# A change to a kernel

A Trainium2 kernel in Tile for eight cores. Each change is traced through the code before it is run; then its result is given, and at the end why.

## The inputs

From the reference program:

~~~python
kernel_name = 'mk_xattn_ffn_d1_seqx_r8_5ba744'
~~~

The reference program's inputs, by name, type and shape, before any split over the cores:

~~~text
x: bfloat16 [16, 256, 128]
ctx_768: bfloat16 [16, 1601, 96]
L0_xattn_Wq: bfloat16 [128, 1024]
L0_xattn_Wk: bfloat16 [96, 1024]
L0_xattn_Wv: bfloat16 [96, 1024]
L0_xattn_Wo: bfloat16 [1024, 128]
L0_xattn_bo: bfloat16 [128]
L0_ffn_router_weight: bfloat16 [32, 128]
L0_ffn_router_bias: bfloat16 [32]
L0_ffn_gate_w: bfloat16 [32, 64, 128]
L0_ffn_up_w: bfloat16 [32, 64, 128]
L0_ffn_down_w: bfloat16 [32, 128, 64]
L0_ffn_shared_gate_w: bfloat16 [128, 128]
L0_ffn_shared_up_w: bfloat16 [128, 128]
L0_ffn_shared_down_w: bfloat16 [128, 128]
~~~

## The kernel

This version passes the check below.

~~~python
from contextlib import ExitStack
from concourse import bass, mybir
from concourse.bass import MemoryType
from concourse.kernels.custom_comms.mesh import tile_mesh_allgather_device
F32 = mybir.dt.float32
F16 = mybir.dt.float16
BF16 = mybir.dt.bfloat16
ALU = mybir.AluOpType
ACTF = mybir.ActivationFunctionType
ENG = mybir.EngineType
PSUM = MemoryType.PSUM
NK = 1601
NT = 13
TAIL = NK - 12 * 128
SHIFT = 64.0
NV = 13
def input_shard_spec():
    s = ("core_a", "core_b", "hbm")
    return {"x": (s, None, None), "ctx_768": (s, None, None)}
class Background:
    def __init__(self):
        self.reset()
    def reset(self):
        self.step = 0
        self.queue = []
        self.pe = self.dve = self.act = 0
        self.credit = 140
        self.forced = False
        self.done = 0
    def add(self, name, gen, due):
        at = next((k for k, i in enumerate(self.queue) if i[3] > due), len(self.queue))
        self.queue.insert(at, [name, gen, self.step, due])
    def run_one(self, item):
        try:
            pe, dve, wait = next(item[1])
            item[2] = self.step + wait
            self.pe -= pe
            self.dve -= dve
        except StopIteration:
            self.queue.remove(item)
    def fill(self, pe, dve):
        self.pe = min(self.pe + pe, pe)
        self.dve = min(self.dve + dve, dve)
        self.act = min(self.act + self.credit, self.credit)
        while self.pe > 0 and self.dve > 0:
            item = next((i for i in self.queue if i[2] <= self.step), None)
            if item is None:
                return
            self.run_one(item)
    def finish(self, name=None):
        while True:
            last = next((i for i in self.queue if i[0] == name), None)
            if not self.queue or (name and last is None):
                return
            self.forced = True
            self.run_one(next(i for i in self.queue if i is last or not name or not i[0].startswith("post")))
            self.forced = False
def kernel(tc, ins, outs):
    nc = tc.nc
    out = outs[0]
    x_d, ctx_d = ins["x"], ins["ctx_768"]
    with ExitStack() as es:
        cp = es.enter_context(tc.tile_pool(name="const", bufs=1))
        wp = es.enter_context(tc.tile_pool(name="work", bufs=3))
        kp = es.enter_context(tc.tile_pool(name="kt", bufs=NV))
        pp = es.enter_context(tc.tile_pool(name="pt", bufs=4))
        dp = es.enter_context(tc.tile_pool(name="dr", bufs=1, space=MemoryType.DRAM))
        ps_s = es.enter_context(tc.tile_pool(name="ps_s", bufs=3, space=PSUM))
        ps_a = es.enter_context(tc.tile_pool(name="ps_a", bufs=2, space=PSUM))
        ps_m = es.enter_context(tc.tile_pool(name="ps_m", bufs=3, space=PSUM))
        es.enter_context(tc.manual_schedule(engines={ENG.PE, ENG.Activation, ENG.DVE, ENG.Pool}))
        vcopy, acopy = nc.vector.tensor_copy, nc.scalar.copy
        def mm_tile(shape, dt=F32):
            return ps_m.tile(shape, dt, tag="mm", name="mm")
        x_sb = cp.tile([128, 4, 128], BF16, name="x_sb")
        ctx_sb = cp.tile([128, 2, NT, 96], BF16, name="ctx_sb")
        wqT = cp.tile([128, 8, 128], BF16, name="wqT")
        wkT = cp.tile([128, 8, 96], BF16, name="wkT")
        wv_sb = cp.tile([96, 1024], BF16, name="wv_sb")
        wo_sb = cp.tile([128, 8, 128], BF16, name="wo_sb")
        bo_sb = cp.tile([128, 128], BF16, name="bo_sb")
        rb_sb = cp.tile([128, 32], BF16, name="rb_sb")
        rwT_sb = cp.tile([128, 1, 32], BF16, name="rwT_sb")
        gT = cp.tile([128, 17, 128], BF16, name="gT")
        uT = cp.tile([128, 17, 128], BF16, name="uT")
        dT = cp.tile([128, 17, 128], BF16, name="dT")
        d_sb = cp.tile([128, 17, 128], BF16, name="d_sb")
        ld = nc.sync.dma_start
        xv = [x_d[0, :, :].rearrange("(p j) h -> p j h", p=128), x_d[1, :, :].rearrange("(j p) h -> p j h", p=128)]
        cv = [ctx_d[b, 0:1536, :].rearrange("(p j) c -> p j c", p=128) for b in range(2)]
        ldt = nc.sync.dma_start_transpose
        ld(out=x_sb[:, 0:2, :], in_=xv[0])
        ld(out=ctx_sb[:, 0, 0:4, :], in_=cv[0][:, 0:4, :])
        ldt(out=wkT[:, 0:4, :], in_=ins["L0_xattn_Wk"][:, 0:512])
        ldt(out=wqT[:, 0:4, :], in_=ins["L0_xattn_Wq"][:, 0:512])
        ld(out=wv_sb[:], in_=ins["L0_xattn_Wv"][:, :])
        ld(out=ctx_sb[:, 0, 4:12, :], in_=cv[0][:, 4:12, :])
        ld(out=ctx_sb[0:TAIL, 0, 12, :], in_=ctx_d[0, 1536:NK, :])
        ldt(out=wkT[:, 4:8, :], in_=ins["L0_xattn_Wk"][:, 512:1024])
        ldt(out=wqT[:, 4:8, :], in_=ins["L0_xattn_Wq"][:, 512:1024])
        ld(out=x_sb[:, 2:4, :], in_=xv[1])
        ld(out=ctx_sb[:, 1, 0:12, :], in_=cv[1])
        ld(out=ctx_sb[0:TAIL, 1, 12, :], in_=ctx_d[1, 1536:NK, :])
        ldt(out=rwT_sb[:], in_=ins["L0_ffn_router_weight"][:, :])
        ld(out=bo_sb[:], in_=ins["L0_xattn_bo"][:].partition_broadcast(128))
        ld(out=rb_sb[:], in_=ins["L0_ffn_router_bias"][:].partition_broadcast(128))
        ld(out=wo_sb[:], in_=ins["L0_xattn_Wo"][:, :].rearrange("(c p) d -> p c d", p=128))
        ld(out=d_sb[:, 0:16, :].rearrange("p c (k i) -> p (c k) i", k=2),
           in_=ins["L0_ffn_down_w"][:, :, :].rearrange("e h i -> h e i"))
        ld(out=d_sb[:, 16, :], in_=ins["L0_ffn_shared_down_w"][:, :])
        for w, (routed, shared) in ((gT, ("gate_w", "shared_gate_w")), (uT, ("up_w", "shared_up_w"))):
            ldt(out=w[:, 0:16, :].rearrange("h c i -> h (c i)").unsqueeze(1),
                in_=ins["L0_ffn_" + routed][:, :, :].rearrange("e i h -> (e i) h"))
            ldt(out=w[:, 16:17, :], in_=ins["L0_ffn_" + shared][:, :])
        ldt(out=dT[:], in_=d_sb[:].rearrange("h c i -> h (c i)"))
        idb = cp.tile([128, 128], BF16, name="idb")
        idh = cp.tile([128, 128], F16, name="idh")
        idf = cp.tile([128, 128], F32, name="idf")
        warm = cp.tile([128, 512], BF16, name="warm")
        nc.vector.memset(warm[:], 0.0)
        nc.gpsimd.memset(idf[:], 0.0)
        nc.gpsimd.affine_select(out=idf[:], in_=idf[:], compare_op=ALU.not_equal, fill=1.0, base=0,
                                pattern=[[-1, 128]], channel_multiplier=1)
        nhalf = cp.tile([128, 4], F32, name="nhalf")
        nc.gpsimd.memset(nhalf[:], -0.5)
        vcopy(out=idb[:], in_=idf[:])
        vcopy(out=idh[:], in_=idf[:])
        def pe_warm(n, cols=512):
            w = ps_a.tile([128, 512], F32, name="acc", tag="acc")
            for _ in range(n):
                nc.tensor.matmul(w[:, 0:cols], warm[:, 0:128], warm[:, 0:cols], start=True, stop=True)
        pe_warm(6)
        def ln_stats(src, mv, t):
            st = wp.tile([128, 6], F32, name="st", tag="st")
            nc.vector.bn_stats(out=st[:], in_=src)
            nc.vector.bn_aggr(out=mv[:, t, :], in_=st[:])
        def ln_rstd(mv, rs, t0, t1):
            nc.vector.tensor_scalar(out=rs[:, t0:t1], in0=mv[:, t0:t1, 1], scalar1=1e-5, scalar2=None, op0=ALU.add)
            nc.gpsimd.tensor_tensor(out=rs[:, t0:t1], in0=rs[:, t0:t1], in1=nhalf[:, t0:t1], op=ALU.pow)
        def ln_apply(dst, src, mv, rs, t):
            nc.vector.tensor_scalar(out=dst, in0=src, scalar1=mv[:, t, 0:1], scalar2=rs[:, t:t + 1],
                                    op0=ALU.subtract, op1=ALU.mult)
        xn = cp.tile([128, 4, 128], F16, name="xn")
        xnT = cp.tile([128, 512], F16, name="xnT")
        mva = cp.tile([128, 4, 2], F32, name="mva")
        rsa = cp.tile([128, 4], F32, name="rsa")
        def ln1_stats(b):
            for t in (2 * b, 2 * b + 1):
                ln_stats(x_sb[:, t, :], mva, t)
            ln_rstd(mva, rsa, 2 * b, 2 * b + 2)
        def ln1_apply(b):
            for t in (2 * b, 2 * b + 1):
                ln_apply(xn[:, t, :], x_sb[:, t, :], mva, rsa, t)
        def ln1_tr(b, eng):
            pt = mm_tile([128, 256], F16)
            for i in range(2):
                nc.tensor.transpose(pt[:, i * 128:(i + 1) * 128], xn[:, 2 * b + i, :], idh[:])
            eng(out=xnT[:, b * 256:(b + 1) * 256], in_=pt[:])
        ctxT = cp.tile([97, 2, NK], BF16, name="ctxT")
        QP = cp.tile([97, 2, 16, 256], F16, name="QP")
        nc.gpsimd.memset(ctxT[96:97, 0, :], SHIFT)
        nc.gpsimd.memset(QP[96:97, 0, 0:2, :], 0.0)
        def ctx_transpose(b, j0, j1, eng):
            pt = mm_tile([96, 1024], BF16)
            for j in range(j0, j1):
                n = 128 if j < 12 else TAIL
                nc.tensor.transpose(pt[:, (j - j0) * 128:(j - j0) * 128 + n], ctx_sb[0:n, b, j, :],
                                    idb[0:n, 0:n])
            n = min(NK, j1 * 128) - j0 * 128
            eng(out=ctxT[0:96, b, j0 * 128:j0 * 128 + n], in_=pt[:, 0:n])
        Am = cp.tile([128, 16, 96], F16, name="Am")
        def a_mm(p0, p1, e1, e2):
            n = p1 - p0
            ms = [mm_tile([128, 4, 96]) for _ in range(2)]
            for p in range(p0, p1):
                for sd in range(2):
                    o = sd * 64
                    nc.tensor.matmul(ms[sd][:, p - p0, :], wqT[o:o + 64, p, :], wkT[o:o + 64, p, :],
                                     start=True, stop=True)
            av = Am[:].rearrange("c (p s) d -> c p s d", s=2)
            for sd, e in enumerate((e1, e2)):
                e(out=av[:, p0:p1, sd, :], in_=ms[sd][:, 0:n, :])
        def q_proj(b, p):
            if (b, p) == (0, 0):
                for i, eng in enumerate((acopy, vcopy)):
                    m = mm_tile([96, 256])
                    nc.tensor.matmul(m[:], Am[:, i, :], xnT[:, 0:256], start=True, stop=True)
                    eng(out=QP[0:96, b, i, :], in_=m[:])
            else:
                m = mm_tile([96, 2, 256])
                for i in range(2):
                    nc.tensor.matmul(m[:, i, :], Am[:, 2 * p + i, :], xnT[:, b * 256:(b + 1) * 256], start=True, stop=True)
                vcopy(out=QP[0:96, b, 2 * p:2 * p + 2, :], in_=m[:])
        VT = {}
        def v_alloc(b, p):
            VT[b, p] = kp.tile([128, NT, 2, 65], F16, name="vt", tag="vt")
            nc.gpsimd.memset(VT[b, p][:, :, :, 64:65], 1.0)
        def v_proj(b, p, c, eng=None):
            v = VT[b, p]
            j0, j1 = 4 * c, min(4 * c + 4, NT)
            n = 128 if c < 3 else TAIL
            m = mm_tile([128, 4, 2, 64])
            for j in range(j0, j1):
                nc.tensor.matmul(m[0:n, j - j0, :, :], ctxT[0:96, b, j * 128:j * 128 + n],
                                 wv_sb[:, p * 128:(p + 1) * 128], start=True, stop=True)
            (eng or vcopy)(out=v[0:n, j0:j1, :, 0:64], in_=m[0:n, 0:j1 - j0, :, :])
        ln1_stats(0)
        ctx_transpose(0, 0, 4, acopy)
        pe_warm(2)
        a_mm(0, 1, acopy, acopy)
        ln1_apply(0)
        ln1_tr(0, vcopy)
        v_alloc(0, 0)
        q_proj(0, 0)
        v_proj(0, 0, 0, acopy)
        pe_warm(2)
        sel = cp.tile([32, 2048], F16, name="sel")
        tiny = cp.tile([128, 32], F32, name="tiny")
        gs_t = [cp.tile([128, 8], F32, name="gs%d" % t) for t in range(4)]
        def late_consts():
            nc.gpsimd.memset(sel[:], 1.0)
            nc.gpsimd.affine_select(out=sel[:], in_=sel[:], compare_op=ALU.is_ge, fill=0.0, base=0,
                                    pattern=[[1, 2048]], channel_multiplier=-64)
            nc.gpsimd.affine_select(out=sel[:], in_=sel[:], compare_op=ALU.is_ge, fill=0.0, base=63,
                                    pattern=[[-1, 2048]], channel_multiplier=64)
            nc.gpsimd.memset(onesf[:], 1.0)
            nc.gpsimd.iota(tiny[:], pattern=[[-1, 32]], base=0, channel_multiplier=0,
                           allow_small_or_imprecise_dtypes=True)
            nc.gpsimd.tensor_scalar(out=tiny[:], in0=tiny[:], scalar1=1e-20, scalar2=0.0, op0=ALU.mult, op1=ALU.add)
            for t in range(4):
                nc.gpsimd.memset(gs_t[t][:], -3e38)
        rwT = cp.tile([128, 32], F32, name="rwT")
        xb = cp.tile([128, 4, 128], F32, name="xb")
        rbf = cp.tile([128, 32], F32, name="rbf")
        def small_prep():
            nc.gpsimd.tensor_scalar(out=rwT[:], in0=rwT_sb[:, 0, :], scalar1=0.5, scalar2=0.0, op0=ALU.mult, op1=ALU.add)
            for t in range(4):
                nc.gpsimd.tensor_tensor(out=xb[:, t, :], in0=x_sb[:, t, :], in1=bo_sb[:], op=ALU.add)
            nc.gpsimd.tensor_scalar(out=rbf[:], in0=rb_sb[:], scalar1=2.0, scalar2=1.0, op0=ALU.mult, op1=ALU.add)
        nc.gpsimd.memset(QP[96:97, 0, 2:16, :], 0.0)
        nc.gpsimd.memset(ctxT[96:97, 1, :], SHIFT)
        nc.gpsimd.memset(QP[96:97, 1, :, :], 0.0)
        bg = Background()
        def g_q(b, p):
            q_proj(b, p)
            yield 262, 598, 0
        def g_v(b, p):
            while bg.done < 8 * b + p - NV + 1:
                yield 0, 0, 1
            v_alloc(b, p)
            for c in range(4):
                v_proj(b, p, c)
                yield (264, 598, 0) if c < 3 else (66, 200, 0)
        def g_start():
            ctx_transpose(0, 4, 8, vcopy)
            yield 264, 600, 0
            v_proj(0, 0, 1)
            yield 264, 598, 0
            ctx_transpose(0, 8, 13, vcopy)
            yield 330, 700, 0
            v_proj(0, 0, 2)
            yield 264, 598, 0
            v_proj(0, 0, 3)
            yield 66, 200, 0
        def g_a(p0, p1):
            a_mm(p0, p1, vcopy, vcopy)
            yield 100 * (p1 - p0), 800, 0
        def g_b1():
            ln1_stats(1)
            yield 0, 700, 3
            ln1_apply(1)
            yield 0, 400, 1
            ln1_tr(1, vcopy)
            yield 131, 330, 0
            for j0, j1 in ((0, 4), (4, 8), (8, 12), (12, 13)):
                ctx_transpose(1, j0, j1, vcopy)
                yield 264, 598, 0
        def g_w():
            late_consts()
            small_prep()
            yield 0, 0, 8
            m = mm_tile([128, 32])
            nc.tensor.matmul(m[:], onesf[:], rwT[:], start=True, stop=True)
            nc.vector.scalar_tensor_tensor(out=rwT[:], in0=m[:], scalar=-1.0 / 128, in1=rwT[:], op0=ALU.mult, op1=ALU.add)
            yield 66, 100, 0
        OT = [cp.tile([128, 8, 128], F16, name="oT%d" % t) for t in range(4)]
        RL = cp.tile([128, 64], F32, name="RL")
        fin_a = cp.tile([128, 386], BF16, name="fin_a")
        fin_b = cp.tile([64, 256], BF16, name="fin_b")
        rl_used = [0]
        class Unit:
            def __init__(self, b, tiles, p):
                self.b, self.tiles, self.p = b, tiles, p
                self.nq = len(tiles)
                self.w = 128 * self.nq
                self.per = 2 // self.nq
                self.q0 = (tiles[0] % 2) * 128
                self.steps = [list(range(j, min(j + self.per, 12))) for j in range(0, 12, self.per)] + [[12]]
                self.acc = None
                self.sims, self.pts = {}, {}
            def rows(self, i):
                return 128 if self.steps[i][0] < 12 else TAIL
            def sim(self, i):
                if i == 0:
                    bg.finish("q%d_%d" % (self.b, self.p))
                s = ps_s.tile([128, self.per, 2, self.w], F32, name="s", tag="s")
                n = self.rows(i)
                for k, j in enumerate(self.steps[i]):
                    nc.tensor.matmul(s[0:n, k, :, :], ctxT[:, self.b, j * 128:j * 128 + n],
                                     QP[:, self.b, 2 * self.p:2 * self.p + 2, self.q0:self.q0 + self.w],
                                     start=True, stop=True)
                self.sims[i] = s
            def exp(self, i):
                n, nj = self.rows(i), len(self.steps[i])
                pt = pp.tile([128, self.per, 2, self.w], BF16, name="pt", tag="pt")
                nc.scalar.activation(out=pt[0:n, 0:nj, :, :], in_=self.sims.pop(i)[0:n, 0:nj, :, :], func=ACTF.Exp,
                                     scale=0.125)
                self.pts[i] = pt
            def av(self, i):
                if self.acc is None:
                    bg.finish("v%d_%d" % (self.b, self.p))
                    self.acc = ps_a.tile([128, 4, 128], F32, name="acc", tag="acc")
                n, pt = self.rows(i), self.pts.pop(i)
                for k, j in enumerate(self.steps[i]):
                    for h in range(2):
                        for t in range(self.nq):
                            nc.tensor.matmul(self.acc[:, h * self.nq + t, 0:65], pt[0:n, k, h, t * 128:t * 128 + 128],
                                             VT[self.b, self.p][0:n, j, h, :],
                                             start=(j == 0 and h == 0 and t == 0), stop=(j == 12),
                                             skip_group_check=True)
                if i == len(self.steps) - 1:
                    self.norm()
            def norm(self):
                bg.done += 1
                nq, ns = self.nq, 2 * self.nq
                rl = RL[:, rl_used[0]:rl_used[0] + ns]
                rl_used[0] += ns
                nc.vector.reciprocal(out=rl, in_=self.acc[:, 0:ns, 64])
                on = wp.tile([128, 2, 2, 64], F16, name="on", tag="on")
                nc.vector.tensor_tensor(
                    out=on[:, 0:nq, :, :].rearrange("q t h d -> q h t d"),
                    in0=self.acc[:, 0:ns, 0:64].rearrange("q (h t) d -> q h t d", t=nq),
                    in1=rl.rearrange("q (h t) -> q h t", t=nq).unsqueeze(3).to_broadcast([128, 2, nq, 64]),
                    op=ALU.mult)
                def g():
                    yield 0, 100, 3
                    tp = mm_tile([128, nq, 128], F16)
                    for i in range(nq):
                        nc.tensor.transpose(tp[:, i, :], on[:, i, :, :], idh[:])
                    for i, t in enumerate(self.tiles):
                        vcopy(out=OT[t][:, self.p, :], in_=tp[:, i, :])
                    yield 66 * nq, 200 * nq, 0
                bg.add("fin%d_%d" % (self.tiles[0], self.p), g(), -1)
        posts = {}
        def post_bufs(nt, key):
            n = nt * 128
            if key in posts:
                posts[key]["routed"] = 0
                return posts[key]
            posts[key] = dict(
                key=key, nt=nt, n=n, routed=0,
                x1=cp.tile([128, nt, 128], F32, name="x1" + key),
                xn2=cp.tile([128, nt, 128], F32, name="xn2" + key),
                xnTf=cp.tile([128, n], F32, name="xnTf" + key),
                xnTh=cp.tile([128, n], F16, name="xnTh" + key),
                wT=cp.tile([32, n], F16, name="wT" + key),
                hid=cp.tile([128, 17, n], F16, name="hid" + key),
                mv=cp.tile([128, 2, 2], F32, name="mv" + key),
                rs=cp.tile([128, 2], F32, name="rs" + key))
            if key != "t":
                posts[key]["wd"] = dp.tile([32, n], F16, name="wd" + key)
                posts[key]["wb"] = cp.tile([128, 16, n], F16, name="wb" + key)
            return posts[key]
        def wo_mm(y, t, c):
            nc.tensor.matmul(y, OT[t][:, c, :], wo_sb[:, c, :], start=(c == 0), stop=(c == 7))
        def x1_stats(B, i, t, y):
            nc.vector.tensor_tensor(out=B["x1"][:, i, :], in0=y, in1=xb[:, t, :], op=ALU.add)
            ln_stats(B["x1"][:, i, :], B["mv"], i)
        def x1_transpose(B):
            tp = mm_tile([128, 512])
            for i in range(B["nt"]):
                nc.tensor.transpose(tp[:, i * 128:(i + 1) * 128], B["xn2"][:, i, :], idf[:])
            return tp[:, 0:B["n"]]
        def g_wo(B, tiles):
            for i, t in enumerate(tiles):
                y = mm_tile([128, 128])
                for c in range(4):
                    wo_mm(y[:], t, c)
                yield 264, 0, 0
                for c in range(4, 8):
                    wo_mm(y[:], t, c)
                x1_stats(B, i, t, y[:])
                yield 264, 500, 0
            nt = len(tiles)
            ln_rstd(B["mv"], B["rs"], 0, nt)
            yield 0, 100, 3
            for i in range(nt):
                ln_apply(B["xn2"][:, i, :], B["x1"][:, i, :], B["mv"], B["rs"], i)
            yield 0, 200 * nt, 4
            tp = x1_transpose(B)
            vcopy(out=B["xnTh"][:], in_=tp)
            vcopy(out=B["xnTf"][:], in_=tp)
            yield 132 * nt, 400 * nt, 3
        def router_logits(B):
            lg = mm_tile([128, B["nt"], 32])
            for i in range(B["nt"]):
                nc.tensor.matmul(lg[:, i, :], B["xnTf"][:, i * 128:(i + 1) * 128], rwT[:], start=True, stop=True)
            return lg
        def router_tanh(B, lg, scale=1.0):
            th = wp.tile([128, B["nt"], 32], F32, name="rth", tag="rth")
            nc.scalar.activation(out=th[:], in_=lg[:], func=ACTF.Tanh, scale=scale)
            return th
        def router_pick(B, th, t, scale):
            nt = B["nt"]
            def tl(name, shape, dt=F32):
                return wp.tile([128] + shape, dt, name=name, tag=name)
            v = nc.vector
            sf = tl("sf", [nt, 32])
            v.tensor_tensor(out=sf[:], in0=th[:], in1=rbf[:].unsqueeze(1).to_broadcast([128, nt, 32]), op=ALU.add)
            yield
            m8 = tl("m8", [nt, 4, 8])
            for i in range(nt):
                for g in range(4):
                    v.max(out=m8[:, i, g, :], in_=sf[:, i, g * 8:(g + 1) * 8])
            yield
            g8 = tl("g8", [nt, 8])
            for i in range(nt):
                v.tensor_tensor(out=gs_t[t + i][:, 0:4], in0=m8[:, i, :, 0], in1=m8[:, i, :, 1], op=ALU.add)
            sc = tl("sc", [nt, 32])
            v.tensor_scalar(out=sc[:], in0=th[:], scalar1=1.0, scalar2=None, op0=ALU.add)
            yield
            for i in range(nt):
                v.max(out=g8[:, i, :], in_=gs_t[t + i][:])
            yield
            tm = tl("tm", [nt, 32])
            for i in range(nt):
                v.scalar_tensor_tensor(out=tm[:, i, :].rearrange("p (g e) -> p g e", g=4),
                                       in0=gs_t[t + i][:, 0:4].unsqueeze(2).to_broadcast([128, 4, 8]),
                                       scalar=g8[:, i, 1:2],
                                       in1=sf[:, i, :].rearrange("p (g e) -> p g e", g=4),
                                       op0=ALU.is_ge, op1=ALU.mult)
            yield
            v.tensor_tensor(out=tm[:], in0=tm[:], in1=tiny[:].unsqueeze(1).to_broadcast([128, nt, 32]), op=ALU.add)
            yield
            t8 = tl("t8", [nt, 8])
            for i in range(nt):
                v.max(out=t8[:, i, :], in_=tm[:, i, :])
            yield
            ws = tl("wsel", [nt, 32])
            sm = tl("sm", [nt])
            for i in range(nt):
                v.scalar_tensor_tensor(out=ws[:, i, :], in0=tm[:, i, :], scalar=t8[:, i, 3:4], in1=sc[:, i, :],
                                       op0=ALU.is_ge, op1=ALU.mult, accum_out=sm[:, i:i + 1])
            yield
            v.tensor_scalar(out=sm[:], in0=sm[:], scalar1=2e-20, scalar2=None, op0=ALU.add)
            yield
            v.reciprocal(out=sm[:], in_=sm[:])
            yield
            wh = tl("wh", [nt, 32], F16)
            for i in range(nt):
                v.tensor_scalar(out=wh[:, i, :], in0=ws[:, i, :], scalar1=sm[:, i:i + 1], scalar2=scale, op0=ALU.mult,
                                op1=ALU.mult)
            B["wh"] = wh
        def router_T(B, tp, eng):
            for i in range(B["nt"]):
                nc.tensor.transpose(tp[:, i * 128:(i + 1) * 128], B["wh"][:, i, :], idh[:])
            eng(out=B["wT"][:], in_=tp)
        def g_router(B, t):
            lg = router_logits(B)
            yield 100, 0, 1
            th = router_tanh(B, lg)
            yield 0, 0, 1
            for _ in router_pick(B, th, t, 1.25):
                yield 0, 150 * B["nt"], 1
            yield 0, 150, 3
            tp = mm_tile([32, 512], F16)
            router_T(B, tp[:, 0:B["n"]], vcopy)
            nc.sync.dma_start(out=B["wd"][:], in_=B["wT"][:])
            wv_ = B["wd"][:].rearrange("(c k) n -> k c n", k=2)
            for k in range(2):
                nc.sync.dma_start(out=B["wb"][k * 64:(k + 1) * 64, :, :], in_=wv_[k].partition_broadcast(64))
            B["routed"] = bg.step + 15
            yield 66 * B["nt"], 330, 0
        def chunk_gu(g, u, B, c):
            nc.tensor.matmul(g, gT[:, c, :], B["xnTh"][:], start=True, stop=True)
            nc.tensor.matmul(u, uT[:, c, :], B["xnTh"][:], start=True, stop=True)
        def g_chunk(B, cs):
            n, m = B["n"], len(cs)
            while bg.act < 0 and not bg.forced:
                yield 0, 0, 1
            bg.act -= 264
            gu = mm_tile([128, 2, m, n])
            for i, c in enumerate(cs):
                chunk_gu(gu[:, 0, i, :], gu[:, 1, i, :], B, c)
            yield n * m, 0, 2
            th = wp.tile([128, m, n], F32, name="th", tag="th")
            nc.scalar.activation(out=th[:], in_=gu[:, 0], func=ACTF.Tanh, scale=0.5)
            t1 = wp.tile([128, m, n], F32, name="t1", tag="t1")
            nc.vector.scalar_tensor_tensor(out=t1[:], in0=th[:], scalar=1.0, in1=gu[:, 0], op0=ALU.add, op1=ALU.mult)
            yield 0, m * n + 80, 0
            h = B["hid"][:, cs[0]:cs[0] + m, :]
            if cs == [16]:
                nc.vector.scalar_tensor_tensor(out=h, in0=t1[:], scalar=0.5, in1=gu[:, 1], op0=ALU.mult, op1=ALU.mult)
            else:
                nc.vector.tensor_tensor(out=h, in0=t1[:], in1=gu[:, 1], op=ALU.mult)
            yield 0, m * n + 80, 0
        def g_hid(B):
            while not B["routed"] or (B["routed"] > bg.step and not bg.forced):
                yield 0, 0, 1
            for c in range(0, 16, 4):
                nc.vector.tensor_tensor(out=B["hid"][:, c:c + 4, :], in0=B["hid"][:, c:c + 4, :],
                                        in1=B["wb"][:, c:c + 4, :], op=ALU.mult)
                yield 0, 2 * B["n"] + 66, 0
        def g_down(B, i, t):
            y = mm_tile([128, 128])
            for c in range(17):
                nc.tensor.matmul(y[:], B["hid"][:, c, i * 128:(i + 1) * 128], dT[:, c, :],
                                 start=(c == 0), stop=(c == 16))
                if c % 6 == 5:
                    yield 400, 0, 0
            nc.vector.tensor_tensor(out=fin_a[:, t * 128:(t + 1) * 128], in0=y[:], in1=B["x1"][:, i, :], op=ALU.add)
            yield 330, 200, 0
        def add_post(tiles, key, due):
            B = post_bufs(len(tiles), key)
            m = 256 // B["n"]
            todo = [[16]] + [list(range(c, c + m)) for c in range(0, 16, m)]
            busy = [0]
            def chunks(second):
                while todo:
                    while second and not bg.forced and any(i[0][0] == "v" for i in bg.queue):
                        yield 0, 0, 1
                    if todo:
                        busy[0] += 1
                        yield from g_chunk(B, todo.pop(0))
                        busy[0] -= 1
            def body():
                while busy[0] or todo:
                    yield 0, 0, 1
                yield from g_hid(B)
                for i, t in enumerate(tiles):
                    yield from g_down(B, i, t)
            def head():
                yield from g_wo(B, tiles)
                for second in (False, True):
                    bg.add("post" + key, chunks(second), due)
                bg.add("post" + key, body(), due)
                yield from g_router(B, tiles[0])
            bg.add("head" + key, head(), -1)
        onesf = cp.tile([128, 128], F32, name="onesf")
        def check_sums():
            cl = wp.tile([128, 64], F32, name="cl", tag="cl", bufs=1)
            bad = wp.tile([128, 1], F32, name="bad", tag="bad", bufs=1)
            nc.vector.tensor_scalar(out=cl[:], in0=RL[:], scalar1=1e-30, scalar2=1e20, op0=ALU.max, op1=ALU.min)
            nc.vector.scalar_tensor_tensor(out=cl[:], in0=cl[:], scalar=1.0, in1=RL[:], op0=ALU.mult,
                                           op1=ALU.not_equal, accum_out=bad[:])
            tot = ps_a.tile([128, 1], F32, name="acc", tag="acc")
            nc.tensor.matmul(tot[:], onesf[:], bad[:], start=True, stop=True)
            return tot
        def flag_sums(tot):
            nc.scalar.copy(out=fin_a[:, 384:386], in_=tot[:].to_broadcast([128, 2]))
        def tail_ffn(y, t):
            B = post_bufs(1, "t")
            x1 = B["x1"][:, 0, :]
            xh = wp.tile([128, 128], F16, name="xh", tag="xh", bufs=1)
            acopy(out=x1, in_=y)
            ln_stats(y, B["mv"], 0)
            ln_rstd(B["mv"], B["rs"], 0, 1)
            pe_warm(4, 256)
            tf = mm_tile([128, 128])
            nc.tensor.transpose(tf[:], x1, idf[:])
            acopy(out=B["xnTf"][:], in_=tf[:])
            pe_warm(3, 256)
            lg = router_logits(B)
            tot = check_sums()
            ln_apply(xh[:], x1, B["mv"], B["rs"], 0)
            th = router_tanh(B, lg, B["rs"][:, 0:1])
            flag_sums(tot)
            gather_a()
            pe_warm(5, 256)
            tp = mm_tile([128, 128], F16)
            nc.tensor.transpose(tp[:], xh[:], idh[:])
            vcopy(out=B["xnTh"][:], in_=tp[:])
            pick = router_pick(B, th, t, 2.5)
            G, W = {}, {}
            def gate(k):
                cs = [16] if k == 4 else list(range(4 * k, 4 * k + 4))
                m = len(cs)
                g = ps_s.tile([128, 4, 128], F32, name="s", tag="s")
                for i, c in enumerate(cs):
                    nc.tensor.matmul(g[:, i, :], gT[:, c, :], B["xnTh"][:], start=True, stop=True)
                sg = wp.tile([128, 4, 128], F16, name="sg", tag="sg", bufs=5)
                G[k] = [cs, sg, g[:, 1:2, :]]
                if k == 4:
                    up(k)
                nc.scalar.activation(out=sg[:, 0:m, :], in_=g[:, 0:m, :], func=ACTF.Silu)
            def up(k):
                if k != 4:
                    G[k][2] = ps_m.tile([128, 4, 128], F32, name="mm", tag="mm")[:]
                for i, c in enumerate(G[k][0]):
                    nc.tensor.matmul(G[k][2][:, i, :], uT[:, c, :], B["xnTh"][:], start=True, stop=True)
            def gu(k):
                gate(k)
                up(k)
            def ucopy(k):
                us = wp.tile([128, 4, 128], F16, name="us", tag="us", bufs=2)
                acopy(out=us[:], in_=G[k][2])
                G[k][2] = us[:]
            def t2(k):
                cs, sg, u = G[k]
                m = len(cs)
                nc.vector.tensor_tensor(out=B["hid"][:, cs[0]:cs[0] + m, :], in0=sg[:, 0:m, :], in1=u, op=ALU.mult)
            def wb(k):
                w = ps_s.tile([128, 4, 128], F32, name="s", tag="s")
                for i in range(4):
                    c = 4 * k + i
                    nc.tensor.matmul(w[:, i, :], sel[:, c * 128:(c + 1) * 128], B["wT"][:], start=True, stop=True)
                W[k] = wp.tile([128, 4, 128], F16, name="wbt", tag="wbt", bufs=4)
                acopy(out=W[k][:], in_=w[:])
            def hid(k, i0=0, i1=4):
                h = B["hid"][:, 4 * k + i0:4 * k + i1, :]
                nc.vector.tensor_tensor(out=h, in0=h, in1=W[k][:, i0:i1, :], op=ALU.mult)
            gate(4)
            gu(0)
            gu(1)
            ucopy(0)
            gu(2)
            ucopy(1)
            yd = ps_a.tile([64, 2, 128], F32, name="acc", tag="acc")
            for j in range(2):
                nc.tensor.matmul(yd[:, j, :], idf[:].rearrange("k (m j) -> k j m", j=2)[:, j, :], x1, start=(j == 0),
                                 stop=False, skip_group_check=True)
            gate(3)
            for _ in range(7):
                next(pick)
            t2(4)
            for _ in pick:
                pass
            tp = ps_a.tile([32, 512], F16, name="acc", tag="acc")
            router_T(B, tp[:, 0:128], vcopy)
            up(3)
            t2(0)
            def down(k):
                for c in G[k][0]:
                    h = B["hid"][:, c, :].rearrange("i (m j) -> i j m", j=2)
                    for j in range(2):
                        nc.tensor.matmul(yd[:, j, :], h[:, j, :], dT[:, c, :], start=False, stop=(c == 15),
                                         skip_group_check=True)
            wb(0)
            t2(1)
            wb(1)
            t2(2)
            hid(0)
            pe_warm(1)
            wb(2)
            down(4)
            wb(3)
            hid(1)
            t2(3)
            down(0)
            hid(2)
            hid(3, 0, 2)
            hid(3, 2, 4)
            down(1)
            down(2)
            down(3)
            acopy(out=fin_b[:], in_=yd[:].rearrange("m j h -> m (j h)"))
        every_a = cp.tile([128, 8, 386], BF16, name="every_a")
        every_b = cp.tile([64, 8, 256], BF16, name="every_b")
        ov = out[:, :, :].rearrange("(r b) (j p) h -> b j p r h", r=8, p=128, j=2)
        groups = [list(range(8))]
        def gather_a():
            tile_mesh_allgather_device(tc, every_a[:], fin_a[:], "R p f -> S p R f", replica_groups=groups)
            nc.sync.dma_start(out=out[:, :, :].rearrange("(r b) (p j) h -> b p r (j h)", r=8, p=128)[0],
                              in_=every_a[:, :, 0:256])
            nc.sync.dma_start(out=ov[1, 0], in_=every_a[:, :, 256:384])
        def gather_b():
            tile_mesh_allgather_device(tc, every_b[:], fin_b[:], "R p f -> S p R f", replica_groups=groups)
            nc.sync.dma_start(out=out[:, :, :].rearrange("(r b) (j m k) h -> b j m r (k h)", r=8, j=2, k=2)[1, 1],
                              in_=every_b[:])
        def true_max():
            zt = cp.tile([128, 97], F16, name="zt")
            nc.vector.memset(zt[:], 0.0)
            for b in range(2):
                for h in range(16):
                    for j in range(2):
                        mx = wp.tile([128, 4], F32, name="mx", tag="mx")
                        for c in range(4):
                            n = min(512, NK - 512 * c)
                            sc = ps_s.tile([128, 512], F32, name="s", tag="s")
                            nc.tensor.matmul(sc[:, 0:n], QP[0:96, b, h, j * 128:(j + 1) * 128],
                                             ctxT[0:96, b, c * 512:c * 512 + n], start=True, stop=True)
                            nc.vector.tensor_reduce(out=mx[:, c:c + 1], in_=sc[:, 0:n], op=ALU.max,
                                                    axis=mybir.AxisListType.X)
                        m1 = wp.tile([128, 1], F32, name="m1", tag="m1")
                        nc.vector.tensor_reduce(out=m1[:], in_=mx[:], op=ALU.max, axis=mybir.AxisListType.X)
                        nc.vector.tensor_scalar(out=zt[:, 96:97], in0=m1[:], scalar1=-1.0 / SHIFT, scalar2=None,
                                                op0=ALU.mult)
                        tp = mm_tile([97, 128], F16)
                        nc.tensor.transpose(tp[:], zt[:], idh[:])
                        vcopy(out=QP[96:97, b, h, j * 128:(j + 1) * 128], in_=tp[96:97, :])
        def run(guarded):
            units = [Unit(0, [0, 1], p) for p in range(8)] + [Unit(1, [2], p) for p in range(8)] + \
                    [Unit(1, [3], p) for p in range(8)]
            flat = [(u, i) for u in units for i in range(len(u.steps))]
            bg.reset()
            rl_used[0] = 0
            if guarded:
                true_max()
                bg.add("v0_0", g_v(0, 0), 1)
            else:
                bg.add("start", g_start(), 1)
                bg.add("a1", g_a(1, 4), 8)
                bg.add("a2", g_a(4, 8), 40)
                bg.add("b1", g_b1(), 70)
                bg.add("w", g_w(), 90)
                for p in range(8):
                    if p:
                        bg.add("q0_%d" % p, g_q(0, p), 13 * p - 3)
                    bg.add("q1_%d" % p, g_q(1, p), 102 + 7 * p - 3)
            for p in range(8):
                if p:
                    bg.add("v0_%d" % p, g_v(0, p), 13 * p - 3)
                bg.add("v1_%d" % p, g_v(1, p), 104 + 7 * p - 2)
            flat[0][0].sim(0)
            flat[1][0].sim(1)
            if not guarded:
                pe_warm(2)
            late = None
            for s, (u, i) in enumerate(flat):
                bg.step = s
                ui = units.index(u)
                if ui == 8 and i == 5:
                    bg.finish("fin0_7")
                    add_post([0, 1], "b0", 110)
                if ui == 16 and i == 5:
                    bg.finish("fin2_7")
                    add_post([2], "b1a", 170)
                u.exp(i)
                if s + 2 < len(flat):
                    flat[s + 2][0].sim(flat[s + 2][1])
                if late:
                    late[0].av(late[1])
                bg.fill(*((165, 440) if u.b == 0 else (300, 480 if ui < 12 else 650)))
                late = (u, i)
            bg.finish()
            v, k = late
            quick = wp.tile([128, 1], F32, name="quick", tag="quick", bufs=1)
            nc.scalar.activation(out=quick[:], in_=nhalf[:, 0:1], func=ACTF.Silu)
            v.av(k)
            yw = mm_tile([128, 128])
            nc.tensor.matmul(yw[:], idb[:], x_sb[:, 3, :], start=True, stop=False)
            nc.tensor.matmul(yw[:], idb[:], bo_sb[:], start=False, stop=False)
            for c in range(7):
                nc.tensor.matmul(yw[:], OT[3][:, c, :], wo_sb[:, c, :], start=False, stop=False)
            bg.finish()
            nc.tensor.matmul(yw[:], OT[3][:, 7, :], wo_sb[:, 7, :], start=False, stop=True)
            tail_ffn(yw[:], 3)
            gather_b()
        run(False)
        unsafe = cp.tile([1, 1], mybir.dt.int32, name="unsafe")
        nc.vector.tensor_reduce(out=unsafe[:], in_=every_a[0:1, :, 384], op=ALU.max, axis=mybir.AxisListType.X)
        rv = nc.values_load(unsafe[0:1, 0:1], min_val=0, max_val=1 << 20)
        with tc.If(rv > 0, preferred_fallthrough_block=False):
            run(True)
~~~

## The check

Each version is built for the chip and then run in the instruction-level simulator with its race detector on. The run must end, and the outputs must be finite and agree with the reference within bounds. A version can fail by a data race, a semaphore race, a deadlock, NaN or inf, wrong values, a read of memory that it has not written, or a refusal by the build. The simulator fills memory that was never written with NaN and refuses most reads of bytes that still belong to an earlier tile. Tile gives a tile its slot at its first write; tiles of one tag take their slots in the order in which the code first writes them, while other ready work may be reordered; a deadlock over slots is found when the kernel is built.

## Change 1, to the kernel above

~~~diff
--- before.py
+++ after.py
@@ -472,7 +472,7 @@
             yield 0, 0, 1
             for _ in router_pick(B, th, t, 1.25):
                 yield 0, 150 * B["nt"], 1
-            yield 0, 150, 3
+            yield 0, 150, 5
             tp = mm_tile([32, 512], F16)
             router_T(B, tp[:, 0:B["n"]], vcopy)
             nc.sync.dma_start(out=B["wd"][:], in_=B["wT"][:])
@@ -709,13 +709,13 @@
                 bg.add("v0_0", g_v(0, 0), 1)
             else:
                 bg.add("start", g_start(), 1)
-                bg.add("a1", g_a(1, 4), 8)
-                bg.add("a2", g_a(4, 8), 40)
+                bg.add("a1", g_a(1, 4), 6)
+                bg.add("a2", g_a(4, 8), 30)
                 bg.add("b1", g_b1(), 70)
                 bg.add("w", g_w(), 90)
                 for p in range(8):
                     if p:
-                        bg.add("q0_%d" % p, g_q(0, p), 13 * p - 3)
+                        bg.add("q0_%d" % p, g_q(0, p), 13 * p - 6)
                     bg.add("q1_%d" % p, g_q(1, p), 102 + 7 * p - 3)
             for p in range(8):
                 if p:
@@ -740,7 +740,7 @@
                     flat[s + 2][0].sim(flat[s + 2][1])
                 if late:
                     late[0].av(late[1])
-                bg.fill(*((165, 440) if u.b == 0 else (300, 480 if ui < 12 else 650)))
+                bg.fill(*((300, 700) if ui == 0 else (165, 440) if u.b == 0 else (300, 480 if ui < 12 else 650)))
                 late = (u, i)
             bg.finish()
             v, k = late
~~~

### Trace

1. Hunks in order.
   - `g_router`: the wait before `tp = mm_tile([32, 512], F16)` goes from 3 steps to 5. It touches `wh`, `wT`, `wd`, `wb`, `routed`, and tag `mm` (3 PSUM slots).
   - Due values: `a1` 8→6, `a2` 40→30, `q0_p` 13p-3→13p-6. These order the emission of `Am` and `QP` writes.
   - `fill`: units with `ui == 0` get (300, 700) instead of (165, 440), in both `run(False)` and `run(True)`. No shape, operand or buffer changes.

2. Does the new order put an `Am` write behind its reader? `add` inserts before the first larger due. The queue starts start 1, a1 6, q0_1 7, v0_1 10, q0_2 20, v0_2 23, a2 30, q0_3 33, v0_3 36, q0_4 46. `q_proj(0, p)` reads `Am[:, 2p..2p+1]`. Pairs 1 to 3 come from a1, ahead of q0_1, and pairs 4 to 7 from a2, ahead of q0_4. The last, q0_7, has due 85. Each `g_a` emits its whole body on its first `next`, and neither waits, so `fill` cannot skip past them.

3. Is `ctxT` written before `sim` reads it in unit 0? `sim(4)` is emitted at step 2 and `sim(8)` at step 6.
   - Step 0: budget 300/700; the transpose of 4..8 costs 264/600, leaving 36/100; `v_proj(0,0,1)` leaves -228/-498.
   - Step 1: 72/202; the transpose of 8..13 leaves -258/-498.
   - Step 2: 42/202; `v_proj(0,0,2)` leaves -222/-396.
   - Step 3: 78/304; `v_proj(0,0,3)` leaves 12/104, start ends, and a1 leaves -288/-696.

   Chunks 4..7 are therefore written in step 0 and 8..12 in step 1. `av(4)` is emitted in step 5 and `av(8)` in step 9, after their V writes. All of these moved earlier than under the 165/440 budget.

4. Is `q0_1` ready at its first `sim`? Unit 1's `sim(0)` is emitted at step 11 and calls `bg.finish("q0_1")`, which runs a1 and then q0_1 if they remain. For a middle unit, `q0_4` is forced at step 50 if it remains, with a2 ahead of it. The last, unit 7, is emitted at step 89. `QP` has a separate plane per head, so early projection overwrites nothing.

5. Can V work run too far ahead and exhaust the 13 `vt` slots? `while bg.done < 8 * b + p - NV + 1` holds index 13 until one unit has normalised. The yield `0, 0, 1` moves that item to the next step, so `fill` passes on. In `finish`, a gated item ahead of the target would spin, but v1_5 needs only done ≥ 1 and v1_7 done ≥ 3. Both are long met when dues near 137 to 151 are forced.

6. Could earlier work wait on DMA in a cycle? The initial SP loads write constant tiles and read inputs, apart from `dT` reading `d_sb`, itself loaded. None waits on PE. PE may idle for `wqT[:, 4:8]` or `ctx_sb` batch 1, nothing more.

7. Does the enlarged budget hold more `mm` slots at once? In unit 0 the queued bodies are `g_start`, `g_a`, `g_q`, `g_v`, `g_b1` and `g_w`. Each allocates its tile and emits the evacuating copy or DVE read before its next yield. None suspends while holding one.

8. Later, `g_chunk`, `lg` and `y` do hold `mm` tiles across yields. The 3→5 wait is taken after `router_tanh` has read `lg` and before `tp` exists, so it retains no PSUM. It does shift which chunk meets `tp`: two chunks plus `tp` is three slots, and `tp` is released by the `vcopy` emitted in the same call. The chunk readers on ACT and DVE come a few steps later, behind exps whose sims are emitted two steps ahead. The exact interleaving over some hundred steps is not formed here; no cycle appears.

9. Can the longer router wait let `g_hid` read stale `wb`? `g_hid` loops while `not B["routed"]`, and `routed` is set after the DMAs are emitted. At the end, plain `bg.finish()` takes the head first (due -1), so the router finishes before the body. `wh` has three work slots and two routers per run. A head begun at step 165 still has 50 steps left of 216.

10. `run(True)` lacks `q` items, so `finish("q...")` returns at once. Its v0_0 has due 1 and is forced at the first `av`. The larger budget only advances V projections.

11. No definite fault emerges. The riskiest change is moved `Am`/`QP` emission, closed by dues 6 < 7 and 30 < 46; the residual risk is an `mm` slot cycle from shifted chunk timing. The forecast is a pass.

Verdict before the run: it passes the check (chance of passing: 86 in 100).

### Result

The version passed the check.

## Why change 1 passed

A near version read memory that it had not written, or went out of bounds:

~~~text
concourse.bass_interp.WorkerFailure: Worker process crashed during simulation: 1 (exit code 1), 2 (exit code 1), 3 (exit code 1), 4 (exit code 1), 5 (exit code 1), 6 (exit code 1), 7 (exit code 1), 8 (exit code 1)
Worker 1 raised RuntimeError: Attempt to read data for sbuf tensor Am_183 (id: 30) accessed memory that's uninitialized
(The other workers' errors are in this exception's `raised`, and on stderr.)
~~~

From that version to this one:

~~~diff
--- before.py
+++ after.py
@@ -710,5 +710,5 @@
             else:
                 bg.add("start", g_start(), 1)
-                bg.add("a1", g_a(1, 4), 8)
+                bg.add("a1", g_a(1, 4), 6)
                 bg.add("a2", g_a(4, 8), 30)
                 bg.add("b1", g_b1(), 70)
~~~

The weak place is the order in which `a1` and `q0_1` are emitted. Before the loop, `a_mm(0, 1, acopy, acopy)` writes only `Am[:, 0:2]`. `q_proj(0, 1)` reads `Am[:, 2]` and `Am[:, 3]`, which `g_a(1, 4)` writes. Nothing makes `q0_1` wait for `a1`; only the queue position from `add` (insert before the first larger due) decides.

This version moves `q0_1` to due 13 - 6 = 7 and `a1` to 6, so `bg.add("a1", g_a(1, 4), 6)` keeps `a1` in front. The near version left `a1` at 8, behind 7. By the trace's budget count, `g_start` ends in step 3 with 12/104 left, so the next item, `q0_1`, would run at once. The message names `Am_183` as uninitialized; the pair is that matmul read and the missing `a_mm` copy, because no other projection of the near version stands ahead of its `a_mm`. The only differing line is a1's due.

The same order holds elsewhere: `a2` at 30 precedes `q0_4` at 46. In the passing kernel, 8 before 10 and 40 before 49 protected the same reads. The rule comes from the code: program order of emission must put the write before the read.

On a chip. No chip run of this version is shown, and a pass in the simulator leaves that open.

The trace in hindsight. Step 2 decided it: "a1 6, q0_1 7" is the pair that the near version reversed, and step 4 rightly adds that `finish` follows queue order. One false count: step 9's "two routers per run" leaves out `tail_ffn`, whose `router_pick` also writes tag `wh`, so there are three per run; three work slots still hold them. Step 3's "All of these moved earlier" is also not exact: under 165/440 the transpose of 4..8 is emitted in step 0 as well, and only the pieces of `g_start` after it moved earlier. The budget numbers of step 3, and the 50 of 216 steps in step 9, recount correctly. Step 8 left the interleaving of chunks unformed, so its close was partly a guess; the pass settles that this version's build found no slot deadlock in the `mm` tag.

To carry over. When due values in a priority queue of emitted work are moved, list the new order and, for a producer and a consumer that are queued together and never wait, like `a1` and `q0_1`, check that the producer's due stays below that of its first consumer, since no wait in these generators restores the order.
